# A change to a kernel

A Trainium2 kernel in raw Bass. Each change is traced through the code before it is run; then its result is given, and at the end why.

## The inputs

The reference program's inputs, by name, type and shape:

~~~text
L0_attn_x: float32 [16, 256, 128]
L0_attn_Wk: float32 [128, 128]
L0_attn_Wq: float32 [128, 128]
L0_attn_Wv: float32 [128, 128]
L0_ffn_gate_w: float32 [64, 128]
L0_ffn_gate_bias: float32 [64]
L0_ffn_eg_w: float32 [64, 64, 128]
L0_ffn_eu_w: float32 [64, 64, 128]
L0_ffn_ed_w: float32 [64, 128, 64]
L0_ffn_sg_w: float32 [128, 128]
L0_ffn_su_w: float32 [128, 128]
L0_ffn_sd_w: float32 [128, 128]
L0_c: float32 [16, 128]
L0_wmod: float32 [128, 768]
~~~

## The kernel

This version passes the check below. Parts that the changes do not touch are left out, as marked.

~~~python
from contextlib import ExitStack
# ... lines 2 to 7 stand in the diff
AX_X = mybir.AxisListType.X
P = 128
BATCH, SEQ, D = 16, 256, 128
TOKENS = BATCH * SEQ
CT = 512
NC_ = TOKENS // CT
TPC = CT // P
BPC = CT // SEQ
E, INTER, GROUPS, TOPG, TOPK = 64, 64, 8, 4, 6
# ... lines 17 to 24 stand in the diff
EPS = 1e-5
BIG = 1e30
def build(nc, x, cT, wmod, wqT, wkT, wv, gate_wT, gate_bias, w_gu, w_down, comb_dram, out):
    with ExitStack() as ctx:
        def sb(name, shape, dt=F32):
            return ctx.enter_context(nc.sbuf_tensor(name, shape, dt))
        def sem(name):
            return ctx.enter_context(nc.semaphore(name))
# ... lines 33 to 43 stand in the diff
        cT_sb = sb("cT_sb", [P, BATCH])
        silu_c = sb("silu_c", [P, BATCH])
        mod_tmp = sb("mod_tmp", [P, 2, D])
        wmod_sb = sb("wmod_sb", [P, NMOD * D])
        wqT_sb = sb("wqT_sb", [P, D])
        wkT_sb = sb("wkT_sb", [P, D])
        wv_sb = sb("wv_sb", [P, D])
        wqk = sb("wqk", [P, D])
        gate_sb = sb("gate_sb", [P, E])
        bias_sb = sb("bias_sb", [P, E])
        modT = sb("modT", [P, NMOD, BATCH])
        ga_row = sb("ga_row", [BATCH, D])
        ga_all = sb("ga_all", [P, BATCH, D])
        x_all = sb("x_all", [P, TPC * NC_, D])
# ... lines 58 to 61 left out
        xn = [sb(f"xn{n}", [P, TPC, D]) for n in (1, 2)]
        hT = sb("hT", [P, CT])
        gT = sb("gT", [P, CT])
        v_sb = sb("v_sb", [P, TPC, D])
        neg_max = sb("neg_max", [P, TPC])
        sums = sb("sums", [P, TPC])
# ... lines 68 to 74 stand in the diff
        grp_gt = sb("grp_gt", [P, TPC, GROUPS])
        grp_eq = sb("grp_eq", [P, TPC, GROUPS])
        grp_run = sb("grp_run", [P, TPC, GROUPS])
        masked = sb("masked", [P, TPC, E])
        top = sb("top", [P, TPC, 8])
        top_gt = sb("top_gt", [P, TPC, 8])
        cnt = sb("cnt", [P, TPC])
        e_gt = sb("e_gt", [P, TPC, E])
# ... lines 83 to 109 stand in the diff
        x_in = [sem(f"x_in{c}") for c in range(NC_)]
        consts_done = sem("consts_done")
        pool_step = sem("pool_step")
        dve_step = sem("dve_step")
# ... lines 114 to 137 left out
        h2T_done = sem("h2T_done")
        logit_mm = sem("logit_mm")
# ... lines 140 to 142 left out
        combT_done = sem("combT_done")
        act_max_done = sem("act_max_done")
        act_done = sem("act_done")
# ... lines 146 to 168 stand in the diff
        gate_ps = [bank[0], bank[2]]
# ... lines 170 to 179 stand in the diff
        def _(sp):
            for dst, src in ((cT_sb[:], cT), (wqT_sb[:], wqT), (wkT_sb[:], wkT), (wmod_sb[:], wmod),
                             (wv_sb[:], wv), (gate_sb[:], gate_wT),
                             (bias_sb[:], gate_bias.partition_broadcast(P))):
# ... lines 184 to 230 stand in the diff
            def link(ins):
                n[0] += 1
                ins.then_inc(pool_step, 1)
                pool.wait_ge(pool_step, n[0])
            link(nc.gpsimd.memset(ident[:], 0.0))
            link(nc.gpsimd.memset(causal[:], 0.0))
            link(nc.gpsimd.memset(tri[:], 1.0))
            nc.gpsimd.affine_select(out=ident[:], in_=ident[:], compare_op=ALU.not_equal, fill=1.0,
                                    base=0, pattern=[[-1, P]], channel_multiplier=1).then_inc(consts_done, 1)
# ... lines 240 to 274 stand in the diff
            nc.scalar.activation(silu_c[:], cT_sb[:], ACT.Exp, scale=-1.0).then_inc(expc_done, 1)
            act_e.wait_ge(mod_mm, 1)
            nc.scalar.activation(wqk[:], bank[0][:, 0:D], ACT.Copy, scale=float(D) ** -0.5).then_inc(wqk_ready, 1)
            for n in range(BATCH // 4):
                act_e.wait_ge(gab_mm, n + 1)
                nc.scalar.copy(ga_all[:, 4 * n:4 * n + 4, :].rearrange("p b d -> p (b d)"),
                               bank[3 + n][:]).then_inc(gab_ready, 1)
            def modulate(dst, k, src, shift, scale, c, done):
                for q in range(BPC):
                    b = BPC * c + q
                    w = slice(SEQ * q, SEQ * (q + 1))
                    ins = nc.scalar.activation(dst[:, w], src[:, w], ACT.Identity,
                                               bias=modT[:, shift, b:b + 1], scale=modT[:, scale, b:b + 1])
                ins.then_inc(done, 1)
            def attend_a(c):
                act_e.wait_ge(xnT_done[0], c + 1)
                wait(act_e, s_mm, BPC * c)
                if c == 0:
                    act_e.wait_ge(mod_ready, 1)
                modulate(hT, 0, bank[0], SA, CA, c, hT_done)
                act_e.wait_ge(g_mm, c + 1)
                nc.scalar.copy(gT[:], bank[1][:]).then_inc(gT_done, 1)
            def attend_b(c):
                for q in range(BPC):
                    act_e.wait_ge(max_done, BPC * c + q + 1)
                    wait(act_e, pT_mm, BPC * (c - 1) + q + 1)
                    wait(act_e, x2_done, c)
                    for r, w in enumerate((slice(0, P), slice(P, SW))):
                        ins = nc.scalar.activation(probs[:, q, w], bank[3 + q][:, w], ACT.Exp,
# ... lines 304 to 306 left out
                for q in range(BPC):
                    act_e.wait_ge(pT_mm, BPC * c + q + 1)
                    wait(act_e, o_mm, c)
# ... lines 310 to 316 stand in the diff
                nc.scalar.activation(score[:].rearrange("p t e -> p (t e)"), bank[6][:, 0:TPC * E], ACT.Exp,
# ... lines 318 to 375 stand in the diff
                nc.tensor.matmul(bank[1][:, k * BATCH:(k + 1) * BATCH], wmod_sb[:, k * D:(k + 1) * D],
                                 silu_c[:], start=True, stop=True)
            nc.tensor.matmul(bank[2][0:BATCH, 0:D], silu_c[:], wmod_sb[:, GA * D:(GA + 1) * D],
                             start=True, stop=True).then_inc(mod_mm, 1)
            pe.wait_ge(mod_ready, 1)
            for b in range(BATCH):
                ins = nc.tensor.matmul(bank[3 + b // 4][:, (b % 4) * D:(b % 4 + 1) * D],
                                       ident[0:BATCH, b:b + 1].broadcast_to([BATCH, P]), ga_row[:],
# ... lines 384 to 388 left out
            def transposes(k, dst, c):
                pe.wait_ge(xn_done[k], c + 1)
                for t in range(TPC):
                    ins = nc.tensor.transpose(dst[:, t * P:(t + 1) * P], xn[k][:, t, :], ident[:])
                ins.then_inc(xnT_done[k], 1)
            def attend_a(c):
                wait(pe, pT_done, BPC * c - 1)
                transposes(0, bank[0], c)
            def attend_b(c):
                wait(pe, pT_done, BPC * c)
                pe.wait_ge(hT_done, c + 1)
                nc.tensor.matmul(bank[1][:], wqk[:], hT[:], start=True, stop=True).then_inc(g_mm, 1)
                wait(pe, x2_done, c)
# ... lines 402 to 405 left out
            def attend_c(c):
                pe.wait_ge(gT_done, c + 1)
                for q in range(BPC):
                    wait(pe, probs_done, BPC * (c - 1) + q + 1)
# ... lines 410 to 418 left out
            def attend_d(c):
                for q in range(BPC):
                    pe.wait_ge(probs_done, BPC * c + q + 1)
                    for r in range(3):
                        ins = nc.tensor.transpose(bank[q][:, r * P:(r + 1) * P], probs[:, q, r * P:(r + 1) * P],
                                                  ident[:])
                    ins.then_inc(pT_mm, 1)
                pe.wait_ge(v_done, c + 1)
                for q in range(BPC):
                    pe.wait_ge(pT_done, BPC * c + q + 1)
                    o = bank[2]
                    at = 2 * q * D
                    nc.tensor.matmul(o[:, at:at + D], probsT[:, q, 0:P], v_sb[:, 2 * q, :], start=True, stop=True)
                    nc.tensor.matmul(o[:, at + D:at + 2 * D], probsT[:, q, P:2 * P], v_sb[:, 2 * q, :],
                                     start=True, stop=False)
                    ins = nc.tensor.matmul(o[:, at + D:at + 2 * D], probsT[:, q, 2 * P:SW], v_sb[:, 2 * q + 1, :],
                                           start=False, stop=True)
                ins.then_inc(o_mm, 1)
            def route_a(c):
                wait(pe, h2T_done, c)
                transposes(1, bank[5], c)
            def route_b(c):
# ... lines 441 to 456 stand in the diff
                if c >= 1:
                    route_a(c - 1)
# ... lines 459 to 461 left out
                    route_b(c - 1)
# ... lines 463 to 542 stand in the diff
            n = [0]
            def link(ins):
                n[0] += 1
                ins.then_inc(dve_step, 1)
# ... lines 547 to 556 stand in the diff
            link(v.tensor_scalar(silu_c[:], silu_c[:], 1.0, None, ALU.add))
            link(v.reciprocal(silu_c[:], silu_c[:]))
            v.tensor_tensor(silu_c[:], silu_c[:], cT_sb[:], ALU.mult).then_inc(siluc_done, 1)
            dve.wait_ge(mod_mm, 2)
            link(v.tensor_copy(modT[:].rearrange("p k b -> p (k b)"), bank[1][:, 0:NMOD * BATCH]))
            for k in (CA, CB):
                v.tensor_scalar(modT[:, k, :], modT[:, k, :], 1.0, None, ALU.add)
            link(v.tensor_copy(ga_row[:], bank[2][0:BATCH, 0:D]))
            for g, w in ((modT[:, GB, :], BATCH), (ga_row[:], D)):
                m = mod_tmp[0:g.shape[0], :, 0:w]
                link(v.tensor_scalar(m[:, 0, :], g, 0.0, None, ALU.is_ge))
                link(v.scalar_tensor_tensor(out=m[:, 0, :], in0=g, scalar=0.25, in1=m[:, 0, :],
                                            op0=ALU.max, op1=ALU.mult))
                link(v.tensor_scalar(m[:, 1, :], g, 0.0, None, ALU.is_lt))
                link(v.scalar_tensor_tensor(out=m[:, 1, :], in0=g, scalar=-0.25, in1=m[:, 1, :],
                                            op0=ALU.min, op1=ALU.mult))
                link(v.tensor_tensor(g, m[:, 0, :], m[:, 1, :], ALU.add))
            dve.sem_inc(mod_ready, 1)
            def moments(k, c):
# ... lines 576 to 583 left out
                v.tensor_scalar(veps[k][:], mv[k][:, :, 1], EPS, None, ALU.add).then_inc(var_done[k], 1)
            def normalise(k, c):
                dve.wait_ge(rstd_done[k], c + 1)
                wait(dve, xnT_done[k], c)
# ... lines 588 to 591 left out
            def gated_values(c):
# ... lines 593 to 595 left out
                wait(dve, o_mm, c)
# ... lines 597 to 602 left out
            def maxima(c):
                wait(dve, probs_done, BPC * c)
                for q in range(BPC):
                    dve.wait_ge(s_mm, BPC * c + q + 1)
# ... lines 607 to 610 left out
            def residual(c):
                dve.wait_ge(probs_done, BPC * (c + 1))
# ... lines 613 to 619 left out
                dve.sem_inc(x2_done, 1)
# ... lines 621 to 631 left out
            def routing(c):
# ... lines 633 to 641 left out
                pick(grp[:], seg_g[:], grp_top[:, :, TOPG - 1:TOPG], grp_top[:], top_gt[:], grp_gt[:], grp_eq[:],
                     grp_run[:], TOPG, GROUPS)
                link(v.tensor_tensor(masked[:].rearrange("p t (g e) -> p (t g) e", g=GROUPS),
                                     score[:].rearrange("p t (g e) -> p (t g) e", g=GROUPS),
                                     grp_gt[:].rearrange("p t g -> p (t g)").unsqueeze(2)
                                     .broadcast_to([P, TPC * GROUPS, GE]), ALU.mult))
                for t in range(TPC):
                    ins = v.max(top[:, t, :], masked[:, t, :])
                link(ins)
                pick(masked[:], seg_e[:], top[:, :, TOPK - 1:TOPK], top[:], top_gt[:], e_gt[:], e_eq[:],
                     e_run[:], TOPK, E)
                v.tensor_tensor(masked[:], masked[:], e_gt[:], ALU.mult)
                link(v.tensor_reduce(wsum[:], top[:, :, 0:TOPK], AX_X, ALU.add))
# ... lines 655 to 665 stand in the diff
                if c >= 1:
# ... lines 667 to 674 left out
                if c >= 1:
# ... lines 676 to 738 stand in the diff
    import concourse.bacc as bacc
# ... lines 740 to 748 stand in the diff
        "wmod": a["wmod"],
# ... lines 750 to 754 left out
        "w_gu": np.concatenate([gates, ups], axis=1).transpose(0, 2, 1),
        "w_down": downs.transpose(0, 2, 1),
    }
    arrays = {k: np.ascontiguousarray(v) for k, v in arrays.items()}
# ... lines 759 to 765 stand in the diff
    return r.results[0][_OUT]
~~~

## The check

Each version is built for the chip and then run in the instruction-level simulator with its race detector on. The run must end, and the outputs must be finite and agree with the reference within bounds. A version can fail by a data race, a semaphore race, a deadlock, NaN or inf, wrong values, a read of memory that it has not written, or a refusal by the build. The simulator fills memory that was never written with NaN and refuses most reads of bytes that still belong to an earlier tile. The race detector takes semaphore waits and drains, with what follows from them, as order. Queue order serves between TensorE's matmuls and transposes, except in the row-tile case below; on another engine it does not order a compute instruction's write after an earlier compute instruction's read, whatever the distance. It also counts as data races, when nothing orders them, two engines on one PSUM bank and 32-partition quadrant, reads included; two matmuls from different row tiles of one tiling mode into one bank and quadrant; and two Pool instructions in which different Q7 cores both read or both write the same 16 partitions, the cores being counted from each operand's start partition. A wait on an engine's compute instruction covers its earlier compute instructions. Most reads of SBUF or PSUM bytes last written under another tensor's name are refused, padding included.

## Change 1, to the kernel above

~~~diff
--- before.py
+++ after.py
@@ -2,6 +2,7 @@
 import concourse.bass as bass
 from concourse import mybir
 F32 = mybir.dt.float32
+F32R = mybir.dt.float32r
 I32 = mybir.dt.int32
 ALU = mybir.AluOpType
 ACT = mybir.ActivationFunctionType
@@ -17,8 +18,8 @@
 GE = E // GROUPS
 NSH = 2
 EA = E + NSH
-QUAD = 4
-LIST = -(-EA // QUAD) * QUAD
+LIST = E + 2
+MAX_LOOPS = (LIST - 2) // 4
 NMOD = 6
 SA, CA, GA, SB, CB, GB = range(NMOD)
 SW = P + SEQ
@@ -33,11 +34,12 @@
         bank = [ctx.enter_context(nc.psum_tensor(f"bank{i}", [P, 512], F32)) for i in range(8)]
         ident = sb("ident", [P, P])
         causal = sb("causal", [P, P])
-        tri = sb("tri", [EA, EA])
+        tri = sb("tri", [E, E])
         place_no = sb("place_no", [P, LIST])
         expert_no = sb("expert_no", [P, 1])
         ones = sb("ones", [P, 1])
-        quad_start = sb("quad_start", [1, LIST // QUAD])
+        loop_start = sb("loop_start", [1, MAX_LOOPS])
+        zeros = sb("zeros", [P, TOKENS // P])
         seg_e = sb("seg_e", [P, TPC, E])
         seg_g = sb("seg_g", [P, TPC, GROUPS])
         half_neg = sb("half_neg", [P, TPC])
@@ -68,7 +70,9 @@
         rsum = sb("rsum", [P, TPC])
         probs = sb("probs", [P, BPC, SW])
         probsT = sb("probsT", [P, BPC, SW])
-        h2T = sb("h2T", [P, TOKENS])
+        h2T = sb("h2T", [P, CT])
+        h2_hi = sb("h2_hi", [P, TOKENS], F32R)
+        h2_lo = sb("h2_lo", [P, TOKENS], F32R)
         score = sb("score", [P, TPC, E])
         grp = sb("grp", [P, TPC, GROUPS])
         grp_top = sb("grp_top", [P, TPC, 8])
@@ -83,27 +87,27 @@
         e_eq = sb("e_eq", [P, TPC, E])
         e_run = sb("e_run", [P, TPC, E])
         wsum = sb("wsum", [P, TPC])
-        comb = sb("comb", [P, TPC, EA])
-        combT = sb("combT", [EA, NC_, CT])
-        act_max = sb("act_max", [EA, NC_])
-        act = sb("act", [EA, NC_])
-        pos = sb("pos", [EA, NC_])
-        onehot = sb("onehot", [EA, NC_, LIST])
-        comb_list = sb("comb_list", [LIST, 2, CT])
-        lists = sb("lists", [1, NC_ * LIST], I32)
-        before = sb("before", [1, NC_, LIST // QUAD])
-        n_iter = sb("n_iter", [1, NC_])
-        zero8 = sb("zero8", [1, NC_])
-        iter_f = sb("iter_f", [1, NC_ + 1])
-        iter_at = sb("iter_at", [1, NC_ + 1], I32)
-        iter_last = sb("iter_last", [1, NC_], I32)
-        gu = [sb(f"gu_{u}", [P, 2, 2 * INTER]) for u in "ab"]
-        wd = [sb(f"wd_{u}", [P, D]) for u in "ab"]
-        comb_b = [sb(f"comb_{u}", [P, CT]) for u in "ab"]
-        silu = [sb(f"silu_{u}", [P, CT]) for u in "ab"]
-        act_g = [sb(f"weighted_{u}", [P, CT]) for u in "ab"]
-        act_h = [sb(f"hidden_{u}", [P, CT]) for u in "ab"]
-        zeros = sb("zeros", [P, P])
+        comb = sb("comb", [P, TPC, E])
+        combT = sb("combT", [E, 2, CT])
+        act_max = sb("act_max", [E, NC_])
+        act_any = sb("act_any", [E, 1])
+        act = sb("act", [E, 1])
+        pos = sb("pos", [E, 1])
+        onehot = sb("onehot", [E, LIST])
+        lists = sb("lists", [1, LIST], I32)
+        before = sb("before", [1, MAX_LOOPS])
+        n_act = sb("n_act", [1, 1])
+        n_loops = sb("n_loops", [1, 1])
+        ends = sb("ends", [1, 2], I32)
+        gu_raw = sb("gu_raw", [P, 2, 2 * INTER])
+        gu_hi = [sb(f"gu_hi{u}", [P, 2, 2 * INTER], F32R) for u in range(2)]
+        gu_lo = [sb(f"gu_lo{u}", [P, 2, 2 * INTER], F32R) for u in range(2)]
+        wd = [sb(f"wd{u}", [P, D]) for u in range(2)]
+        comb_b = [sb(f"comb_b{u}", [P, TOKENS]) for u in range(2)]
+        silu = [sb(f"silu{n}", [P, CT]) for n in range(2)]
+        weighted = [sb(f"weighted{n}", [P, CT]) for n in range(2)]
+        hidden = [sb(f"hidden{n}", [P, CT]) for n in range(2)]
+        acc = sb("acc", [P, TOKENS])
         yT = [sb(f"yT{n}", [P, CT]) for n in range(2)]
         y = [sb(f"y{n}", [P, TPC, D]) for n in range(2)]
         weights_in = sem("weights_in")
@@ -146,23 +150,24 @@
         pos_mm = sem("pos_mm")
         onehot_done = sem("onehot_done")
         list_mm = sem("list_mm")
-        comb_list_mm = sem("comb_list_mm")
-        comb_list_done = sem("comb_list_done")
+        h2_split = sem("h2_split")
         comb_out = [sem(f"comb_out{n}") for n in range(2)]
         tables_done = sem("tables_done")
-        gu_in = [sem(f"gu_in_{u}") for u in "ab"]
-        wd_in = [sem(f"wd_in_{u}") for u in "ab"]
-        comb_in = [sem(f"comb_in_{u}") for u in "ab"]
-        gate_mm = [sem(f"gate_mm_{u}") for u in "ab"]
-        up_mm = [sem(f"up_mm_{u}") for u in "ab"]
-        silu_done = [sem(f"silu_done_{u}") for u in "ab"]
-        weighted_done = [sem(f"weighted_done_{u}") for u in "ab"]
-        hidden_done = [sem(f"hidden_done_{u}") for u in "ab"]
-        down_mm = [sem(f"down_mm_{u}") for u in "ab"]
-        y_mm = [sem(f"y_mm{n}") for n in range(2)]
-        yT_done = [sem(f"yT_done{n}") for n in range(2)]
-        yT_mm = [sem(f"yT_mm{n}") for n in range(2)]
-        y_done = [sem(f"y_done{n}") for n in range(2)]
+        gu_in = sem("gu_in")
+        gu_high = sem("gu_high")
+        gu_split = sem("gu_split")
+        wd_in = [sem(f"wd_in{u}") for u in range(2)]
+        comb_in = [[sem(f"comb_in{u}_{h}") for h in range(2)] for u in range(2)]
+        gate_mm = sem("gate_mm")
+        up_mm = sem("up_mm")
+        silu_done = sem("silu_done")
+        weighted_done = sem("weighted_done")
+        hidden_done = sem("hidden_done")
+        down_mm = sem("down_mm")
+        acc_done = sem("acc_done")
+        yT_done = sem("yT_done")
+        yT_mm = sem("yT_mm")
+        y_done = sem("y_done")
         y_out = [sem(f"y_out{n}") for n in range(2)]
         x_v = x.rearrange("b (s p) d -> p (b s) d", p=P)
         out_v = out.rearrange("b (s p) d -> p (b s) d", p=P)
@@ -170,10 +175,14 @@
         up_ps = [bank[1], bank[3]]
         out_ps = [bank[4], bank[5]]
         t_ps = [bank[6], bank[7]]
+        def steps(at, c):
+            return at + (NC_ + c + 1)
+        def chunk_cols(c):
+            return slice(CT * c, CT * (c + 1))
         def tiles(c):
             return slice(TPC * c, TPC * (c + 1))
         def wait(eng, s, n):
-            if n > 0:
+            if not isinstance(n, int) or n > 0:
                 eng.wait_ge(s, n)
         block = ctx.enter_context(nc.Block())
         @block.sync
@@ -184,47 +193,48 @@
                 sp.dma_start(dst, src).then_inc(weights_in, 16)
             for c in range(NC_):
                 sp.dma_start(x_all[:, tiles(c), :], x_v[:, tiles(c), :]).then_inc(x_in[c], 16)
+            for k in range(NSH):
+                sp.dma_start(gu_raw[:, :, INTER * k:INTER * (k + 1)],
+                             w_gu[E + k].rearrange("p (h n) -> p h n", h=2)).then_inc(gu_in, 16)
+                sp.dma_start(wd[0][INTER * k:INTER * (k + 1), :], w_down[E + k]).then_inc(wd_in[0], 16)
+            sp.wait_ge(consts_done, 7)
+            sp.dma_start(comb_dram[E:E + 1, :].rearrange("o (p f) -> (o p) f", p=P), zeros[:]).then_inc(comb_out[0], 16)
             for c in range(NC_):
-                sp.wait_ge(comb_list_done, c + 1)
-                sp.dma_start(comb_dram[c * LIST:(c + 1) * LIST, :],
-                             comb_list[:, c % 2, :]).then_inc(comb_out[c % 2], 16)
+                sp.wait_ge(combT_done, c + 1)
+                sp.dma_start(comb_dram[0:E, chunk_cols(c)], combT[:, c % 2, :]).then_inc(comb_out[c % 2], 16)
             sp.wait_ge(tables_done, 1)
-            for half in range(2):
-                sp.wait_ge(comb_out[half], 16 * NC_ // 2)
-            def load_quads(c, lo, hi):
-                with sp.Fori(lo, hi) as i:
-                    at = nc.s_assert_within(sp.snap(c * LIST + (i - lo) * QUAD), 0, NC_ * LIST - QUAD, skip_runtime_bounds_check_because="a chunk has at most LIST places")
-                    for u in range(2):
-                        sp.wait_ge(up_mm[u], i)
-                        who = [sp.value_load(lists[0:1, bass.ds(at + 2 * u + k, 1)], min_val=0, max_val=EA - 1)
-                               for k in range(2)]
-                        for k in range(2):
-                            sp.dma_start(gu[u][:, :, INTER * k:INTER * (k + 1)],
-                                         w_gu[bass.ds(who[k], 1)].rearrange("e p (h n) -> (e p) h n", h=2)
-                                         ).then_inc(gu_in[u], 16)
-                        sp.wait_ge(down_mm[u], i)
+            for n in range(2):
+                sp.wait_ge(comb_out[n], 16 * (NC_ // 2 + 1 - n))
+            def load_pass(q, u):
+                who = [sp.value_load(lists[0:1, bass.ds(2 * q + k, 1)], min_val=0, max_val=E)
+                       for k in range(2)]
+                sp.wait_ge(gu_split, q * NC_ + NC_)
+                for k in range(2):
+                    sp.dma_start(gu_raw[:, :, INTER * k:INTER * (k + 1)],
+                                 w_gu[bass.ds(who[k], 1)].rearrange("e p (h n) -> (e p) h n", h=2)
+                                 ).then_inc(gu_in, 16)
+                sp.wait_ge(down_mm, q * NC_)
+                for h in range(2):
+                    w = slice(TOKENS // 2 * h, TOKENS // 2 * (h + 1))
+                    for k in range(2):
+                        sp.dma_start(comb_b[u][INTER * k:INTER * (k + 1), w],
+                                     comb_dram[bass.ds(who[k], 1), w].broadcast_to([INTER, TOKENS // 2])
+                                     ).then_inc(comb_in[u][h], 16)
+                    if h == 0:
                         for k in range(2):
                             sp.dma_start(wd[u][INTER * k:INTER * (k + 1), :],
                                          w_down[bass.ds(who[k], 1)].rearrange("e p n -> (e p) n")
                                          ).then_inc(wd_in[u], 16)
-            def load_chunk(c):
-                lo = sp.value_load(iter_at[0:1, bass.ds(c, 1)], min_val=1, max_val=NC_ * LIST)
-                hi = sp.value_load(iter_at[0:1, bass.ds(c + 1, 1)], min_val=1, max_val=NC_ * LIST)
-                load_quads(c, lo, hi)
-            def store_chunk(n1, par):
-                sp.wait_ge(y_done[par], n1 + 1)
-                sp.dma_start(out_v[:, bass.ds(2 * TPC * n1 + TPC * (par - 2), TPC), :], y[par][:]
-                             ).then_inc(y_out[par], 16)
-            for par in range(2):
-                load_chunk(par)
-            with sp.Fori(1, NC_ // 2) as n:
-                for par in range(2):
-                    load_chunk(2 * n + par)
-                    store_chunk(n, par)
-            for par in range(2):
-                store_chunk(NC_ // 2, par)
-            for par in range(2):
-                sp.wait_ge(y_out[par], 16 * NC_ // 2)
+            last = sp.value_load(ends[0:1, 0:1], min_val=2, max_val=2 * MAX_LOOPS)
+            with sp.Fori(0, last, 2) as q:
+                load_pass(q, 1)
+                load_pass(q + 1, 0)
+            load_pass(last, 1)
+            for c in range(NC_):
+                sp.wait_ge(y_done, c + 1)
+                sp.dma_start(out_v[:, tiles(c), :], y[c % 2][:]).then_inc(y_out[c % 2], 16)
+            for n in range(2):
+                sp.wait_ge(y_out[n], 16 * NC_ // 2)
         @block.gpsimd
         def _(pool):
             n = [0]
@@ -240,35 +250,42 @@
             nc.gpsimd.affine_select(out=causal[:], in_=causal[:], compare_op=ALU.is_ge, fill=-BIG,
                                     base=0, pattern=[[-1, P]], channel_multiplier=1).then_inc(consts_done, 1)
             nc.gpsimd.affine_select(out=tri[:], in_=tri[:], compare_op=ALU.is_gt, fill=0.0,
-                                    base=0, pattern=[[1, EA]], channel_multiplier=-1).then_inc(consts_done, 1)
+                                    base=0, pattern=[[1, E]], channel_multiplier=-1).then_inc(consts_done, 1)
             nc.gpsimd.iota(place_no[:], pattern=[[1, LIST]], base=0, channel_multiplier=0,
                            allow_small_or_imprecise_dtypes=True).then_inc(consts_done, 1)
-            nc.gpsimd.iota(expert_no[:], pattern=[[0, 1]], base=0, channel_multiplier=1,
+            nc.gpsimd.iota(expert_no[:], pattern=[[0, 1]], base=-E, channel_multiplier=1,
                            allow_small_or_imprecise_dtypes=True).then_inc(consts_done, 1)
-            nc.gpsimd.iota(quad_start[:], pattern=[[QUAD, LIST // QUAD]], base=0, channel_multiplier=0,
+            nc.gpsimd.iota(loop_start[:], pattern=[[4, MAX_LOOPS]], base=2, channel_multiplier=0,
                            allow_small_or_imprecise_dtypes=True).then_inc(consts_done, 1)
+            nc.gpsimd.memset(zeros[:], 0.0).then_inc(consts_done, 1)
             link(nc.gpsimd.memset(half_neg[:], -0.5))
             def deviation(k, c):
                 pool.wait_ge(var_done[k], c + 1)
                 nc.gpsimd.tensor_tensor(rstd[k][:], veps[k][:], half_neg[:], ALU.pow).then_inc(rstd_done[k], 1)
+            def split_rows(c):
+                pool.wait_ge(h2T_done, c + 1)
+                link(nc.gpsimd.tensor_copy(h2_hi[:, chunk_cols(c)], h2T[:]))
+                nc.gpsimd.tensor_tensor(h2_lo[:, chunk_cols(c)], h2T[:], h2_hi[:, chunk_cols(c)],
+                                        ALU.subtract).then_inc(h2_split, 1)
             for c in range(NC_ + 1):
                 if c < NC_:
                     deviation(0, c)
                 if c >= 1:
                     deviation(1, c - 1)
+                    split_rows(c - 1)
+            def weight_pass(at, u):
+                for c in range(NC_):
+                    if c % (NC_ // 2) == 0:
+                        pool.wait_ge(comb_in[u][c // (NC_ // 2)], at * 2 + (16 + 16 * u))
+                    pool.wait_ge(silu_done, steps(at, c))
+                    nc.gpsimd.tensor_tensor(weighted[c % 2][:], silu[c % 2][:], comb_b[u][:, chunk_cols(c)],
+                                            ALU.mult).then_inc(weighted_done, 1)
             pool.wait_ge(tables_done, 1)
-            for u in range(2):
-                nc.gpsimd.memset(act_g[u][:, 0:1], 0.0).then_inc(weighted_done[u], 1)
-            with pool.Fori(0, NC_) as c:
-                lo = pool.value_load(iter_at[0:1, bass.ds(c, 1)], min_val=1, max_val=NC_ * LIST)
-                hi = pool.value_load(iter_at[0:1, bass.ds(c + 1, 1)], min_val=1, max_val=NC_ * LIST)
-                with pool.Fori(lo, hi) as i:
-                    for u in range(2):
-                        pool.wait_ge(silu_done[u], i + 1)
-                        pool.wait_ge(comb_in[u], i * 32)
-                        pool.wait_ge(hidden_done[u], i)
-                        nc.gpsimd.tensor_tensor(act_g[u][:], silu[u][:], comb_b[u][:],
-                                                ALU.mult).then_inc(weighted_done[u], 1)
+            last = pool.value_load(ends[0:1, 1:2], min_val=2 * NC_, max_val=2 * MAX_LOOPS * NC_)
+            with pool.Fori(0, last, 2 * NC_) as at:
+                weight_pass(at, 1)
+                weight_pass(at + NC_, 0)
+            weight_pass(last, 1)
         @block.scalar
         def _(act_e):
             act_e.wait_ge(weights_in, 16 * 7)
@@ -310,7 +327,9 @@
                     nc.scalar.copy(probsT[:, q, :], bank[q][:, 0:SW]).then_inc(pT_done, 1)
             def route_a(c):
                 act_e.wait_ge(xnT_done[1], c + 1)
-                modulate(h2T[:, c * CT:(c + 1) * CT], 1, bank[5], SB, CB, c, h2T_done)
+                wait(act_e, logit_mm, c)
+                wait(act_e, h2_split, c)
+                modulate(h2T, 1, bank[5], SB, CB, c, h2T_done)
             def route_b(c):
                 act_e.wait_ge(logit_mm, c + 1)
                 wait(act_e, comb_done, c)
@@ -318,58 +337,50 @@
                                      scale=-1.0).then_inc(logit_exp, 1)
             def route_c(c):
                 act_e.wait_ge(combT_mm, c + 1)
-                nc.scalar.copy(combT[:, c, :], bank[7][0:EA, :]).then_inc(combT_done, 1)
+                if c >= 2:
+                    act_e.wait_ge(comb_out[c % 2], 16 * (c // 2 + 1 - c % 2))
+                    act_e.wait_ge(act_max_done, c - 1)
+                nc.scalar.copy(combT[:, c % 2, :], bank[7][0:E, :]).then_inc(combT_done, 1)
+            def silu_step(at, c):
+                act_e.wait_ge(gate_mm, steps(at, c))
+                nc.scalar.activation(silu[c % 2][:], gate_ps[c % 2][:], ACT.Silu).then_inc(silu_done, 1)
+            def gated_sums(at, c):
+                act_e.wait_ge(acc_done, steps(at, c))
+                wait(act_e, yT_mm, c - 1)
+                for q in range(BPC):
+                    w = slice(SEQ * q, SEQ * (q + 1))
+                    ins = nc.scalar.activation(yT[c % 2][:, w], acc[:, CT * c + SEQ * q:CT * c + SEQ * (q + 1)],
+                                               ACT.Identity, scale=modT[:, GB, BPC * c + q:BPC * c + q + 1])
+                ins.then_inc(yT_done, 1)
             for c in range(NC_ + 1):
                 if c < NC_:
                     attend_a(c)
                 if c >= 1:
                     route_a(c - 1)
                     route_b(c - 1)
+                if c == NC_:
+                    silu_step(-NC_, 0)
+                    silu_step(-NC_, 1)
                 if c < NC_:
                     attend_b(c)
                 if c >= 1:
                     route_c(c - 1)
-            for c in range(NC_):
-                act_e.wait_ge(comb_list_mm, c + 1)
-                wait(act_e, comb_out[c % 2], 16 * (c // 2))
-                nc.scalar.copy(comb_list[:, c % 2, :], bank[c % 2][0:LIST, :]).then_inc(comb_list_done, 1)
+            for c in range(2, NC_):
+                silu_step(-NC_, c)
             act_e.wait_ge(tables_done, 1)
-            for half in range(2):
-                act_e.wait_ge(comb_out[half], 16 * NC_ // 2)
-            for u in range(2):
-                nc.scalar.activation(silu[u][:, 0:1], ones[:], ACT.Silu).then_inc(silu_done[u], 1)
-            for par in range(2):
-                nc.scalar.copy(yT[par][:, 0:1], ones[:]).then_inc(yT_done[par], 1)
-            def chunk(n, par):
-                c = 2 * n + par
-                lo = act_e.value_load(iter_at[0:1, bass.ds(c, 1)], min_val=1, max_val=NC_ * LIST)
-                hi = act_e.value_load(iter_at[0:1, bass.ds(c + 1, 1)], min_val=1, max_val=NC_ * LIST)
-                with act_e.Fori(lo, hi) as i:
-                    at = nc.s_assert_within(act_e.snap(c * LIST + (i - lo) * QUAD), 0, NC_ * LIST - QUAD, skip_runtime_bounds_check_because="a chunk has at most LIST places")
-                    for u in range(2):
-                        act_e.wait_ge(weighted_done[u], i)
-                        for k in range(2):
-                            act_e.dma_start(comb_b[u][INTER * k:INTER * (k + 1), :],
-                                            comb_dram[bass.ds(at + 2 * u + k, 1), :].broadcast_to([INTER, CT])
-                                            ).then_inc(comb_in[u], 16)
-                    for u in range(2):
-                        act_e.wait_ge(gate_mm[u], i + 1)
-                        act_e.wait_ge(weighted_done[u], i)
-                        nc.scalar.activation(silu[u][:], gate_ps[u][:], ACT.Silu).then_inc(silu_done[u], 1)
-                act_e.wait_ge(y_mm[par], n + 1)
-                act_e.wait_ge(yT_mm[par], n + 1)
-                for q in range(BPC):
-                    w = slice(SEQ * q, SEQ * (q + 1))
-                    ins = nc.scalar.activation(yT[par][:, w], out_ps[par][:, w], ACT.Identity,
-                                               scale=modT[:, GB, bass.ds(c * BPC + q, 1)])
-                ins.then_inc(yT_done[par], 1)
-            with act_e.Fori(0, NC_ // 2) as n:
-                chunk(n, 0)
-                chunk(n, 1)
+            last = act_e.value_load(ends[0:1, 1:2], min_val=2 * NC_, max_val=2 * MAX_LOOPS * NC_)
+            with act_e.Fori(0, last, 2 * NC_) as at:
+                for c in range(2 * NC_):
+                    silu_step(at, c)
+            for c in range(NC_ + 2):
+                if c < NC_:
+                    silu_step(last, c)
+                if c >= 2:
+                    gated_sums(last, c - 2)
         @block.tensor
         def _(pe):
             pe.wait_ge(weights_in, 16 * 7)
-            pe.wait_ge(consts_done, 6)
+            pe.wait_ge(consts_done, 7)
             nc.tensor.matmul(bank[0][:, 0:D], wqT_sb[:], wkT_sb[:], start=True, stop=True).then_inc(mod_mm, 1)
             pe.wait_ge(siluc_done, 1)
             for k in range(NMOD):
@@ -441,16 +452,45 @@
                 pe.wait_ge(h2T_done, c + 1)
                 wait(pe, logit_exp, c)
                 for t in range(TPC):
-                    at = c * CT + t * P
-                    ins = nc.tensor.matmul(bank[6][:, t * E:(t + 1) * E], h2T[:, at:at + P], gate_sb[:],
+                    ins = nc.tensor.matmul(bank[6][:, t * E:(t + 1) * E], h2T[:, t * P:(t + 1) * P], gate_sb[:],
                                            start=True, stop=True)
                 ins.then_inc(logit_mm, 1)
             def route_c(c):
                 pe.wait_ge(comb_done, c + 1)
                 wait(pe, combT_done, c)
                 for t in range(TPC):
-                    ins = nc.tensor.transpose(bank[7][0:EA, t * P:(t + 1) * P], comb[:, t, :], ident[:])
+                    ins = nc.tensor.transpose(bank[7][0:E, t * P:(t + 1) * P], comb[:, t, :], ident[:])
                 ins.then_inc(combT_mm, 1)
+            def gate_up(at, u, c):
+                if c == 0:
+                    pe.wait_ge(gu_split, at + 2 * NC_)
+                if isinstance(at, int):
+                    pe.wait_ge(h2_split, c + 1)
+                hi, lo = h2_hi[:, chunk_cols(c)], h2_lo[:, chunk_cols(c)]
+                for half, dst, done in ((0, gate_ps[c % 2], gate_mm), (1, up_ps[c % 2], up_mm)):
+                    nc.tensor.matmul(dst[:], gu_lo[u][:, half, :], hi, start=True, stop=False)
+                    nc.tensor.matmul(dst[:], gu_hi[u][:, half, :], lo, start=False, stop=False)
+                    nc.tensor.matmul(dst[:], gu_hi[u][:, half, :], hi, start=False, stop=True).then_inc(done, 1)
+            def down(at, u, c):
+                if c == 0:
+                    pe.wait_ge(wd_in[u], at * 2 + (16 + 32 - 16 * u))
+                if c < 0:
+                    u = 1 - u
+                wait(pe, acc_done, steps(at, c - 2))
+                pe.wait_ge(hidden_done, steps(at, c))
+                nc.tensor.matmul(out_ps[c % 2][:], wd[u][:], hidden[c % 2][:], start=True,
+                                 stop=True).then_inc(down_mm, 1)
+            def expert_pass(at, u):
+                for c in range(NC_):
+                    gate_up(at, u, c)
+                    down(at, u, c - 1)
+            def transpose_out(c):
+                pe.wait_ge(yT_done, c + 1)
+                wait(pe, y_done, c - 1)
+                for t in range(TPC):
+                    ins = nc.tensor.transpose(t_ps[c % 2][:, t * P:(t + 1) * P], yT[c % 2][:, t * P:(t + 1) * P],
+                                              ident[:])
+                ins.then_inc(yT_mm, 1)
             for c in range(NC_ + 1):
                 if c < NC_:
                     attend_a(c)
@@ -463,80 +503,37 @@
                 if c < NC_:
                     attend_c(c)
                     attend_d(c)
-                if c >= 1:
+                if c >= 1 and c < NC_:
                     route_c(c - 1)
+            gate_up(-NC_, 0, 0)
+            gate_up(-NC_, 0, 1)
+            route_c(NC_ - 1)
+            down(-NC_, 0, 0)
+            gate_up(-NC_, 0, 2)
             pe.wait_ge(act_done, 1)
-            nc.tensor.matmul(bank[5][0:EA, 0:NC_], tri[:], act[:], start=True, stop=True)
-            nc.tensor.matmul(bank[6][0:1, 0:NC_], ones[0:EA, :], act[:], start=True, stop=True).then_inc(pos_mm, 1)
+            nc.tensor.matmul(bank[6][0:E, 0:1], tri[:], act[:], start=True, stop=True)
+            nc.tensor.matmul(bank[6][0:1, 2:3], ones[0:E, :], act[:], start=True, stop=True).then_inc(pos_mm, 1)
+            down(-NC_, 0, 1)
+            gate_up(-NC_, 0, 3)
             pe.wait_ge(onehot_done, 1)
-            for c in range(NC_):
-                nc.tensor.matmul(bank[3 + c // 4][0:1, (c % 4) * LIST:(c % 4 + 1) * LIST], expert_no[0:EA, :],
-                                 onehot[:, c, :], start=True, stop=True).then_inc(list_mm, 1)
-            for c in range(NC_):
-                wait(pe, comb_list_done, c - 1)
-                nc.tensor.matmul(bank[c % 2][0:LIST, :], onehot[:, c, :], combT[:, c, :],
-                                 start=True, stop=True).then_inc(comb_list_mm, 1)
-            pe.wait_ge(comb_list_done, NC_)
+            nc.tensor.matmul(bank[7][0:1, 0:LIST], expert_no[0:E, :], onehot[:], start=True,
+                             stop=True).then_inc(list_mm, 1)
+            down(-NC_, 0, 2)
+            for c in range(4, NC_):
+                gate_up(-NC_, 0, c)
+                down(-NC_, 0, c - 1)
             pe.wait_ge(tables_done, 1)
-            for u in range(2):
-                for s in (gate_mm[u], up_mm[u], down_mm[u]):
-                    pe.sem_inc(s, 1)
-            for par in range(2):
-                pe.sem_inc(yT_mm[par], 1)
-            def gate_up(u, i, c):
-                xs = h2T[:, bass.ds(c * CT, CT)]
-                pe.wait_ge(gu_in[u], i * 32)
-                pe.wait_ge(silu_done[u], i)
-                nc.tensor.matmul(gate_ps[u][:], gu[u][:, 0, :], xs, start=True,
-                                 stop=True).then_inc(gate_mm[u], 1)
-                pe.wait_ge(hidden_done[u], i)
-                nc.tensor.matmul(up_ps[u][:], gu[u][:, 1, :], xs, start=True,
-                                 stop=True).then_inc(up_mm[u], 1)
-            def down(u, i, par, last=False):
-                pe.wait_ge(wd_in[u], i * 32)
-                pe.wait_ge(hidden_done[u], i + 1)
-                nc.tensor.matmul(out_ps[par][:], wd[u][:], act_h[u][:], start=False, stop=last,
-                                 skip_group_check=True).then_inc(down_mm[u], 1)
-            def transpose_out(n1, par):
-                pe.wait_ge(yT_done[par], n1 + 1)
-                pe.wait_ge(y_done[par], n1)
-                for t in range(TPC):
-                    ins = nc.tensor.transpose(t_ps[par][:, t * P:(t + 1) * P], yT[par][:, t * P:(t + 1) * P],
-                                              ident[:])
-                ins.then_inc(yT_mm[par], 1)
-            def chunk(n, par, has_next=True, out_before=True):
-                c = 2 * n + par
-                lo = pe.value_load(iter_at[0:1, bass.ds(c, 1)], min_val=1, max_val=NC_ * LIST)
-                last = pe.value_load(iter_last[0:1, bass.ds(c, 1)], min_val=2, max_val=NC_ * LIST)
-                pe.wait_ge(yT_done[par], n + 1)
-                nc.tensor.matmul(out_ps[par][:], zeros[:], h2T[:, 0:CT], start=True, stop=False,
-                                 skip_group_check=True)
-                with pe.Fori(lo, last) as i:
-                    gate_up(1, i, c)
-                    down(0, i, par)
-                    gate_up(0, i + 1, c)
-                    down(1, i, par)
-                gate_up(1, last, c)
-                down(0, last, par)
-                if has_next:
-                    gate_up(0, last + 1, c + 1)
-                pe.wait_ge(wd_in[1], last * 32)
-                pe.wait_ge(hidden_done[1], last + 1)
-                nc.tensor.matmul(out_ps[par][:], wd[1][:], act_h[1][:], start=False, stop=True,
-                                 skip_group_check=True).then_inc(down_mm[1], 1)
-                pe.wait_ge(down_mm[1], last + 1)
-                pe.sem_inc(y_mm[par], 1)
-                if out_before:
-                    transpose_out(n + par, 1 - par)
-            gate_up(0, 1, 0)
-            chunk(0, 0, out_before=False)
-            chunk(0, 1)
-            with pe.Fori(1, NC_ // 2 - 1) as n:
-                chunk(n, 0)
-                chunk(n, 1)
-            chunk(NC_ // 2 - 1, 0)
-            chunk(NC_ // 2 - 1, 1, has_next=False)
-            transpose_out(NC_ // 2, 1)
+            last = pe.value_load(ends[0:1, 1:2], min_val=2 * NC_, max_val=2 * MAX_LOOPS * NC_)
+            with pe.Fori(0, last, 2 * NC_) as at:
+                expert_pass(at, 1)
+                expert_pass(at + NC_, 0)
+            for c in range(NC_ + 3):
+                if c < NC_:
+                    gate_up(last, 1, c)
+                if c >= 3:
+                    transpose_out(c - 3)
+                if c <= NC_:
+                    down(last, 1, c - 1)
         @block.vector
         def _(dve):
             v = nc.vector
@@ -547,10 +544,7 @@
                 dve.wait_ge(dve_step, n[0])
             link(v.memset(ones[:], 1.0))
             v.memset(seg_e[:], 1.0)
-            v.memset(seg_g[:], 1.0)
-            v.memset(zeros[:], 0.0)
-            v.memset(zero8[:], 0.0)
-            link(v.memset(comb[:], 1.0))
+            link(v.memset(seg_g[:], 1.0))
             v.memset(seg_e[:, :, 0:1], 0.0)
             link(v.memset(seg_g[:, :, 0:1], 0.0))
             dve.wait_ge(expc_done, 1)
@@ -655,11 +649,45 @@
                 link(v.tensor_scalar(wsum[:], wsum[:], 1e-8, None, ALU.add))
                 link(v.reciprocal(wsum[:], wsum[:]))
                 wait(dve, combT_mm, c)
-                v.tensor_tensor(comb[:, :, NSH:EA], masked[:], wsum[:].unsqueeze(2).broadcast_to([P, TPC, E]),
+                v.tensor_tensor(comb[:], masked[:], wsum[:].unsqueeze(2).broadcast_to([P, TPC, E]),
                                 ALU.mult).then_inc(comb_done, 1)
             def activity(c):
                 dve.wait_ge(combT_done, c + 1)
-                v.tensor_reduce(act_max[:, c:c + 1], combT[:, c, :], AX_X, ALU.max).then_inc(act_max_done, 1)
+                v.tensor_reduce(act_max[:, c:c + 1], combT[:, c % 2, :], AX_X, ALU.max).then_inc(act_max_done, 1)
+            def split_weights(at, u):
+                dve.wait_ge(gu_in, at * 4 + 96)
+                v.tensor_copy(gu_hi[u][:], gu_raw[:]).then_inc(gu_high, NC_)
+                dve.wait_ge(gu_high, at + 3 * NC_)
+                v.tensor_tensor(gu_lo[u][:], gu_raw[:], gu_hi[u][:], ALU.subtract).then_inc(gu_split, NC_)
+            def hidden_step(at, c):
+                if isinstance(at, int):
+                    dve.wait_ge(silu_done, steps(at, c))
+                    src = silu
+                else:
+                    dve.wait_ge(weighted_done, at + (c + 1))
+                    src = weighted
+                dve.wait_ge(up_mm, steps(at, c))
+                v.tensor_tensor(hidden[c % 2][:], up_ps[c % 2][:], src[c % 2][:], ALU.mult).then_inc(hidden_done, 1)
+            def sum_step(at, c):
+                dve.wait_ge(down_mm, steps(at, c))
+                a = acc[:, chunk_cols(c % NC_)]
+                if isinstance(at, int):
+                    v.tensor_copy(a, out_ps[c % 2][:]).then_inc(acc_done, 1)
+                else:
+                    v.tensor_tensor(a, out_ps[c % 2][:], a, ALU.add).then_inc(acc_done, 1)
+            def sums_pass(at, u):
+                for c in range(NC_):
+                    hidden_step(at, c)
+                    sum_step(at, c - 1)
+                    if c == NC_ // 2:
+                        split_weights(at, 1 - u)
+            def finish(c):
+                dve.wait_ge(yT_mm, c + 1)
+                wait(dve, y_out[c % 2], 16 * (c // 2))
+                v.tensor_tensor(y[c % 2][:].rearrange("p t d -> p (t d)"), t_ps[c % 2][:],
+                                x_all[:, tiles(c), :].rearrange("p t d -> p (t d)"), ALU.add).then_inc(y_done, 1)
+            v.memset(acc[:, chunk_cols(NC_ - 1)], 0.0)
+            split_weights(-2 * NC_, 0)
             for c in range(NC_ + 1):
                 if c < NC_:
                     moments(0, c)
@@ -676,63 +704,47 @@
                     routing(c - 1)
                 if c < NC_:
                     residual(c)
-                if c >= 1:
+                if c >= 1 and c < NC_:
                     activity(c - 1)
+            hidden_step(-NC_, 0)
+            hidden_step(-NC_, 1)
+            activity(NC_ - 1)
             dve.wait_ge(act_max_done, NC_)
-            v.tensor_scalar(act[:], act_max[:], 0.0, None, ALU.is_gt).then_inc(act_done, 1)
+            link(v.tensor_reduce(act_any[:], act_max[:], AX_X, ALU.max))
+            v.tensor_scalar(act[:], act_any[:], 0.0, None, ALU.is_gt).then_inc(act_done, 1)
+            sum_step(-NC_, 0)
+            hidden_step(-NC_, 2)
             dve.wait_ge(pos_mm, 1)
-            v.tensor_copy(n_iter[:], bank[6][0:1, 0:NC_])
-            link(v.tensor_copy(pos[:], bank[5][0:EA, 0:NC_]))
-            for c in range(NC_):
-                ins = v.tensor_scalar(onehot[:, c, :], place_no[0:EA, :], pos[:, c:c + 1], act[:, c:c + 1],
-                                      ALU.is_equal, ALU.mult)
-            ins.then_inc(onehot_done, 1)
-            nq = LIST // QUAD
-            link(v.tensor_tensor(before[:], quad_start[:].unsqueeze(1).broadcast_to([1, NC_, nq]),
-                                 n_iter[:].unsqueeze(2).broadcast_to([1, NC_, nq]), ALU.is_lt))
-            link(v.tensor_reduce(n_iter[:], before[:], AX_X, ALU.add))
-            link(v.tensor_scalar(n_iter[:], n_iter[:], 2.0, None, ALU.max))
-            v.memset(iter_f[:, 0:1], 1.0)
-            link(v.tensor_tensor_scan(iter_f[:, 1:NC_ + 1], n_iter[:], zero8[:], 1.0, ALU.add, ALU.add))
-            v.tensor_copy(iter_at[:], iter_f[:])
-            v.tensor_scalar(iter_last[:], iter_f[:, 1:NC_ + 1], -1.0, None, ALU.add)
-            dve.wait_ge(list_mm, NC_)
-            for h in range(2):
-                ins = v.tensor_copy(lists[:, h * 4 * LIST:(h + 1) * 4 * LIST], bank[3 + h][0:1, 0:4 * LIST])
-            link(ins)
-            for u in range(2):
-                dve.sem_inc(hidden_done[u], 1)
-            for par in range(2):
-                dve.sem_inc(y_done[par], 1)
+            v.tensor_copy(n_act[:], bank[6][0:1, 2:3])
+            link(v.tensor_copy(pos[:], bank[6][0:E, 0:1]))
+            v.tensor_scalar(onehot[:], place_no[0:E, :], pos[:], act[:], ALU.is_equal,
+                            ALU.mult).then_inc(onehot_done, 1)
+            link(v.tensor_scalar(before[:], loop_start[:], n_act[:], None, ALU.is_lt))
+            link(v.tensor_reduce(n_loops[:], before[:], AX_X, ALU.add))
+            link(v.tensor_scalar(n_loops[:], n_loops[:], 1.0, None, ALU.max))
+            v.tensor_scalar(ends[:, 0:1], n_loops[:], 2.0, None, ALU.mult)
+            v.tensor_scalar(ends[:, 1:2], n_loops[:], 2.0 * NC_, None, ALU.mult)
+            sum_step(-NC_, 1)
+            hidden_step(-NC_, 3)
+            dve.wait_ge(list_mm, 1)
+            link(v.tensor_scalar(lists[:], bank[7][0:1, 0:LIST], float(E), None, ALU.add))
             dve.sem_inc(tables_done, 1)
-            def finish(n1, par, first=False):
-                c = 2 * n1 + par - 2
-                dve.wait_ge(yT_mm[par], n1 + 1)
-                if not first:
-                    dve.wait_ge(y_out[par], 16 * n1 - 16)
-                v.tensor_tensor(y[par][:].rearrange("p t d -> p (t d)"), t_ps[par][:],
-                                x_all[:, bass.ds(c * TPC, TPC), :].rearrange("p t d -> p (t d)"),
-                                ALU.add).then_inc(y_done[par], 1)
-            def chunk(n, par, before_it=True, first=False):
-                c = 2 * n + par
-                lo = dve.value_load(iter_at[0:1, bass.ds(c, 1)], min_val=1, max_val=NC_ * LIST)
-                hi = dve.value_load(iter_at[0:1, bass.ds(c + 1, 1)], min_val=1, max_val=NC_ * LIST)
-                with dve.Fori(lo, hi) as i:
-                    for u in range(2):
-                        dve.wait_ge(weighted_done[u], i + 1)
-                        dve.wait_ge(up_mm[u], i + 1)
-                        dve.wait_ge(down_mm[u], i)
-                        v.tensor_tensor(act_h[u][:], up_ps[u][:], act_g[u][:], ALU.mult).then_inc(hidden_done[u], 1)
-                if before_it:
-                    finish(n + par, 1 - par, first)
-            chunk(0, 0, before_it=False)
-            chunk(0, 1, first=True)
-            chunk(1, 0, first=True)
-            chunk(1, 1)
-            with dve.Fori(2, NC_ // 2) as m:
-                chunk(m, 0)
-                chunk(m, 1)
-            finish(NC_ // 2, 1)
+            sum_step(-NC_, 2)
+            for c in range(4, NC_):
+                hidden_step(-NC_, c)
+                sum_step(-NC_, c - 1)
+            split_weights(-NC_, 1)
+            last = dve.value_load(ends[0:1, 1:2], min_val=2 * NC_, max_val=2 * MAX_LOOPS * NC_)
+            with dve.Fori(0, last, 2 * NC_) as at:
+                sums_pass(at, 1)
+                sums_pass(at + NC_, 0)
+            for c in range(NC_ + 3):
+                if c < NC_:
+                    hidden_step(last, c)
+                if c <= NC_:
+                    sum_step(last, c - 1)
+                if c >= 3:
+                    finish(c - 3)
 _OUT = "out"
 def kernel(**inputs):
     import numpy as np
@@ -740,9 +752,9 @@
     from concourse.bass_utils import run_bass_kernel_spmd as run
     a = {k[3:]: np.asarray(v) for k, v in inputs.items()}
     sh = lambda w: w.reshape(NSH, INTER, D)
-    gates = np.concatenate([sh(a["ffn_sg_w"]), a["ffn_eg_w"]])
-    ups = np.concatenate([sh(a["ffn_su_w"]), a["ffn_eu_w"]])
-    downs = np.concatenate([a["ffn_sd_w"].reshape(D, NSH, INTER).transpose(1, 0, 2), a["ffn_ed_w"]])
+    gates = np.concatenate([a["ffn_eg_w"], sh(a["ffn_sg_w"])])
+    ups = np.concatenate([a["ffn_eu_w"], sh(a["ffn_su_w"])])
+    downs = np.concatenate([a["ffn_ed_w"], a["ffn_sd_w"].reshape(D, NSH, INTER).transpose(1, 0, 2)])
     arrays = {
         "x": a["attn_x"],
         "cT": a["c"].T,
@@ -759,7 +771,7 @@
     nc = bacc.Bacc("TRN2", target_bir_lowering=False, num_devices=1)
     args = [nc.dram_tensor(k, v.shape, mybir.dt.from_np(v.dtype), kind="ExternalInput").ap()
             for k, v in arrays.items()]
-    args.append(nc.dram_tensor("comb_dram", [NC_ * LIST, CT], F32).ap())
+    args.append(nc.dram_tensor("comb_dram", [E + 1, TOKENS], F32).ap())
     args.append(nc.dram_tensor(_OUT, (BATCH, SEQ, D), F32, kind="ExternalOutput").ap())
     build(nc, *args)
     r = run(nc, [arrays], core_ids=[0])
~~~

### Trace

1. Hunks in order.
 - Names: F32R; LIST=66, MAX_LOOPS=16.
 - Buffers: h2T shrinks to [P,512]; h2_hi/h2_lo, gu_raw, gu_hi/gu_lo, comb_b [P,4096], acc, act_any, ends are new; combT becomes two slots.
 - Semaphores: the FFN ones become running counts (gate_mm, up_mm, silu_done, acc_done, gu_split...).
 - SP: loads shared weights, a zero row and combT chunks, then passes, then stores.
 - Pool: seven constants, split_rows, weight_pass.
 - ACT: route_a/route_c waits, silu_step, gated_sums.
 - PE: gate_up as three F32R matmuls, down, transpose_out; banks 0-3 gate/up, 4/5 out, 6/7 transposes and tables.
 - DVE: split_weights, hidden_step, sum_step, finish, tables.
 - Host: shared experts move to rows 64 and 65; comb_dram is [65,4096].

2. Space. Large items per partition: x_all 16 KiB, h2_hi+h2_lo 32, h2T 2, comb_b 32, acc 16, gu 5, wd 1, silu/weighted/hidden 12, yT/y 8, combT 4, ga_all 8. With the smaller ones the printed names reach roughly 165 KiB, far below about 208.

3. Do the lists cover all experts? Starts are 2,6,...,62. n_act=6 gives one loop: places 4*1+2=6. n_act=7 gives two: 10. n_act=64 gives 16: 66=LIST. Place 2q+k at q=last=32 is at most 65. An empty place gives 0+64=E, whose comb_dram row is `zeros` (4096/128=32 columns, matching) and whose w_gu row exists. A place with an expert gives (e-64)+64=e. `max_val=E` stays within 65 and 66 rows.

4. gu_in. Shared loads give 32; `split_weights(-2*NC_,0)` waits -64+96=32, gu_high -16+24=8, gu_split becomes 8. gate_up(-8) waits 8. load_pass(0) waits 8, gu_in reaches 64; split_weights(-8,1) waits 64, gu_split 16; gate_up(0) waits 16. At at=0, c=4, the split into u=0 waits 96 (q=1 load, which waited gu_split 16). At at=8 it waits 128 (q=2 load, issued before that pass's down_mm wait, so no cycle). Last pass: no split and no further load. Each load starts only after the former full count was consumed, so no mixed increments satisfy a wait.

5. Does split overwrite gu_hi[0] under PE? At at=0, c=4, hidden_step(0,4) has waited up_mm>=13, while pass-0 readers end at 8. The RAW from gu_hi into gu_lo has `dve.wait_ge(gu_high, ...)`.
 An increment of NC_=8 on a compute instruction is unusual, since the Trainium skill's overview gives compute increments as 1. Its Bass-level form takes an amount argument; the printed lines show no refusal, so this stays a residual risk.

6. wd_in and comb_in. wd_in[0]: shared 32, at=-8 waits -16+48=32; at=8 waits 64. wd_in[1]: at=0 waits 32, at=16 waits 64. comb_in[1]: at=0 gives 32, at=16 gives 64; comb_in[0]: at=8 gives 16+16=32. Reuse of comb_b[1] and wd[1] at q=2 waits down_mm 16, which follows hidden_done and so weighted_done. wd[0] at q=1 waits 8, all of pass 0.

7. PSUM reuse. gate_up(c) has no silu wait: can it overwrite bank 0? Order is gate 0, gate 1, down 0, gate 2, down 1, gate 3... Before gate_up(c) comes down(c-2), which waits hidden_done c-1; hidden waited silu_done, or weighted_done which waited silu_done, and itself read up_ps. Both banks are therefore free. Across passes gate 8 follows down 6. The out bank: down c waits acc_done c-1, covering sum c-2; `down(at,u,-1)` waits at+6 and hidden at+8, with wd flipped back to the earlier slot. Right.

8. Entry into pass 0. Banks 0/1 were copied out under pT_done 16, waited in attend_d(7). Bank 2 (o of chunk 7) is read by residual(7); xn_done[1]>=8, waited in route_a(7), postdates it. Banks 3/4 were read before probs_done 16. Bank 5 is read before h2T_done 8; bank 6 before logit_exp 8, reached through comb_done and act_done. Bank 7's list matmul follows activity(7), hence combT_done 8.
 The two tiny bank-6 matmuls use columns 0 and 2, each starting and stopping. As the Trainium skill's PSUM page states, first_mm clears bits and keeps data, so the first result survives.

9. SBUF reuse. hidden[c%2]: sum_step(c-2) waits down_mm before hidden_step(c). silu[c%2] and weighted[c%2]: gate_mm c+1 implies down c-2, hence hidden c-2. h2T: ACT waits logit_mm c and h2_split c. combT: c=2 waits comb_out[0] 32 (zero row plus chunk 0), c=3 waits comb_out[1] 16, c=4 waits 48, plus act_max_done c-1. Final waits 80 and 64 equal five and four stores.

10. acc. Pass 0 copies chunks 0..6 (0,1,2, then 3..6). Chunk 7 is added in the next pass by `sum_step(at,-1)`, the non-int arm, onto `memset(acc[...NC_-1], 0.0)`; later waits cover that memset. Reading a chunk next pass follows down_mm, whose matmul waited acc_done beyond it. Every byte is initialised.

11. Prologue interleave. PE gates 0,1 then route_c(7). ACT does route_b(7), silu 0,1, route_c(7). DVE does routing(7), hidden 0,1, activity(7). No cycle. Then DVE sum 0 needs down 0, hidden 2 needs gate 2, and both stand before the position matmuls; sum 1 and hidden 3 need down 1 and gate 3, before the list matmul; sum 2 comes after the list. It resolves.

12. Tables. act_any, pos, n_act, before, n_loops each have a link before the reader; onehot is signalled. ends precede the linked lists write, so tables_done covers them.

13. Last pass. PE c=3: gate 3, transpose 0 waits yT_done 1; ACT at c=2 needs acc_done last+9, from down 0 at PE c=1. PE c=5: transpose 2 waits y_done 1; DVE finish(0) at c=3 needs down 2 (PE c=3). At c=8 down 7 runs, sum 7 follows, finish 5..7 drain. y_out waits 16*(c//2) fit; the end is 64 each.

14. Numerics and legality. F32R operands are written under F32R by Pool and DVE; hi*hi+hi*lo+lo*hi leaves only lo*lo. Routing still uses fp32 h2T. Shared experts use silu without weight. Pool touches SBUF only and waits between h2_hi and h2_lo. consts_done totals 7. Lines hidden in attention cannot be checked.

15. Forecast: every count agrees. The riskiest access is gate_up overwriting gate_ps with no direct silu wait, closed by `pe.wait_ge(hidden_done, steps(at, c))` in the preceding down. Residual risk lies in the builder's acceptance of the F32R forms, register bounds and increments of 8. A pass is expected.

Verdict before the run: it passes the check (chance of passing: 83 in 100).

### Result

The version passed the check.

## Why change 1 passed

A near version failed with a data race:

~~~text
RaceCondition: Single-core race (core 0)
READ(gu_hi0) without proper synchronization with prior op WRITE(gu_hi0) which is DVE instruction #676, but this READ is only synchronized with DVE instructions through #672.
Prior Instruction I-3054 : DVE TensorCopy wait:S[gu_in]>=R[DVE_tmp_3051] out=[dt.float32r@gu_hi0_set:[[256, 128], [1, 256]]] in=[dt.float32@gu_raw_set:[[256, 128], [1, 256]]]  update:S[dve_step]++1
Current Instruction I-3056 : DVE TensorTensor out=[dt.float32r@gu_lo0_set:[[256, 128], [1, 256]]] in=[dt.float32@gu_raw_set:[[256, 128], [1, 256]], dt.float32r@gu_hi0_set:[[256, 128], [1, 256]]] op=AluOpType.subtract  update:S[gu_split]+=8
~~~

From that version to this one:

~~~diff
--- before.py
+++ after.py
@@ -155,4 +155,5 @@
         tables_done = sem("tables_done")
         gu_in = sem("gu_in")
+        gu_high = sem("gu_high")
         gu_split = sem("gu_split")
         wd_in = [sem(f"wd_in{u}") for u in range(2)]
@@ -656,5 +657,6 @@
             def split_weights(at, u):
                 dve.wait_ge(gu_in, at * 4 + 96)
-                link(v.tensor_copy(gu_hi[u][:], gu_raw[:]))
+                v.tensor_copy(gu_hi[u][:], gu_raw[:]).then_inc(gu_high, NC_)
+                dve.wait_ge(gu_high, at + 3 * NC_)
                 v.tensor_tensor(gu_lo[u][:], gu_raw[:], gu_hi[u][:], ALU.subtract).then_inc(gu_split, NC_)
             def hidden_step(at, c):
@@ -686,7 +688,5 @@
                                 x_all[:, tiles(c), :].rearrange("p t d -> p (t d)"), ALU.add).then_inc(y_done, 1)
             v.memset(acc[:, chunk_cols(NC_ - 1)], 0.0)
-            dve.wait_ge(gu_in, 32)
-            link(v.tensor_copy(gu_hi[0][:], gu_raw[:]))
-            v.tensor_tensor(gu_lo[0][:], gu_raw[:], gu_hi[0][:], ALU.subtract).then_inc(gu_split, NC_)
+            split_weights(-2 * NC_, 0)
             for c in range(NC_ + 1):
                 if c < NC_:
~~~

The easiest place to break was `split_weights`. It is called inside `dve.Fori`, where `gu_lo[u]` reads what the copy just wrote to `gu_hi[u]` on the same engine.

In the near version the copy went through `link`. Its `n[0]` is a Python counter that advances when the body is written, not on each trip. `dve.wait_ge(dve_step, n[0])` is therefore a constant in the loop body. `dve_step` keeps rising, so from the second trip the wait is already met before the copy ends.

The message fits. I-3054 waits `S[gu_in]>=R[DVE_tmp_3051]`, a register value and so a loop copy, and updates `S[dve_step]++1`. I-3056 reads `gu_hi0`, written by #676, but is ordered only through #672. That this was the second trip or later is likely, since the message names no trip.

Here the copy raises `gu_high` by 8, and `dve.wait_ge(gu_high, at + 3 * NC_)` follows the loop register. The prologue splits give 8 and 16, and the loop splits wait 24 at at=0 and 32 at at=8. Each wait needs that trip's own copy.

The deciding rule is that a wait inside a hardware loop, on a semaphore that keeps rising, must grow with the trip. It comes from the code. The Trainium skill's Vector engine page adds that the DRAIN does not make a same-engine read-after-write safe.

The trace in hindsight. Steps 4 and 5 decided it: step 4 computed the `gu_high` wait only for the first split (-16+24=8), and step 5 closed the read of `gu_hi` with that wait. Neither noted why `link` would fail inside `dve.Fori`, nor carried the `gu_high` count into the loop, where it is 24 and then 32.

The pass settles, for the build and simulator, the doubts of steps 5 and 15: increments of 8, register bounds and F32R forms were accepted. Step 8 rests partly on left-out attention and residual lines for banks 2, 3 and 4, and step 14 says that attention lines are hidden. A chip run is not run.

To carry over. When a same-engine write and read move into a hardware loop, check that the wait between them uses the loop register, with an increment per trip that matches its step. A wait on a Python counter is fixed when the body is written and can be met early from the second trip.
